# Image network with quantised convolution, spectral mixing and filter layers

A Trainium2 kernel in raw Bass, and a series of changes to it. Each change is traced through the code, then its result is given.

Each of four batches keeps its image in the SBUF buffer `img`, loaded in eight chunks of 16 rows. The scalar engine scales a chunk into `ybuf`, the vector engine clips and rounds it into `qgrid`, and the tensor engine convolves each four-row tile with nine matmuls into one of the four `CONV_BANKS`. The vector engine adds the scaled sums to the image and the scalar engine sums squares, after which transposes, Fourier matmuls, spectral mixing, a pooled filter layer and a last product layer follow. Buffers in `work` are reused from phase to phase. Order between engines comes from semaphores, most of which count up over all batches, some of them started with a credit for buffers that are free at the outset.

## The inputs

The reference program's inputs, by name, type and shape:

~~~text
x: float32 [4, 32, 256, 256]
L0_conv_weight: float32 [32, 32, 3, 3]
L0_conv_bias: float32 [32]
L1_conv_weights1: float32 [32, 32, 32, 32]
L1_conv_weights2: float32 [32, 32, 32, 32]
L2_conv_conv_w: float32 [32, 32]
L2_conv_conv_b: float32 [32]
L3_conv_conv_w: float32 [1152, 201]
L3_conv_bn_gamma: float32 [1152]
L3_conv_bn_beta: float32 [1152]
L3_conv_bn_mean: float32 [1152]
L3_conv_bn_var: float32 [1152]
~~~

## The kernel

This version passes the check below. Parts that the changes do not touch are left out, as marked.

~~~python
import itertools
from contextlib import ExitStack
import concourse.bass as bass
from concourse import mybir
ALU = mybir.AluOpType
ACT = mybir.ActivationFunctionType
AX = mybir.AxisListType
F32 = mybir.dt.float32
BF16 = mybir.dt.bfloat16
F32R = mybir.dt.float32r
ds = bass.ds
B, C, H, W = 4, 32, 256, 256
P = 128
HO, WO = H // 2, W // 2
PW = WO + 2
IMG_N = (HO + 2) * PW
MODES = 32
RT = 4
NT = HO // RT
TILE = RT * WO
NPOOL = 5
KW = 52
TAPS3 = 9
FEAT = C * 3
EPS = 1e-5
NCH, CR = 8, 16
CN = CR * WO
L1PE = NT + 8 + 2
NPAIR = NT // 2
RP = 2 * RT
NBLK = HO // RP
UN = RT * PW
OUTS = [16 * (NT // 4 - (k > 1)) for k in range(4)]
ARENA = 27968
LINKS = 44
ADDS = 8 + 7
NADDS = ADDS * NPAIR
NTWO = 3 * NPAIR
MIX_AT = (0, 1, 2, 3, 8, 1, 0, 8, 2, 3, 8, 1, 4, 5, 6, 7)
MIX_DONE = (1, 0, 4, 2, 3, 7, 5, 6, 9, 8, 11, 10, 12, 14, 13, 15)
MIX_DVE = (1, 4, 7, 9, 11, 14)
MIX_POOL = (0, 2, 3, 5, 6, 8, 10, 12, 13, 15)
FR = RT + 1
FN = FR * PW
NSH = 6
MXR = 3 * 3 * 3 * WO
MXI = MXR // 3
NW5 = 15
FIRST = (20, 21, 24)
EARLY = 32
AHEAD = 2
MAXV = 127.0
MAGIC = 12582912.0
MAX_ROWS = [(i, jj) for i in range(3) for jj in range(3)]
CST = {}
# ... lines 56 to 60 left out
CST_N = _n
def shifts(radius, m, n):
    found = [(d, 2 * d + m - n + radius) for d in (-1, 0, 1)]
    found = [(d, k) for d, k in found if 0 <= k <= 2 * radius]
    return found[0][0], found[0][1], len(found)
def pool_adds(k, n):
    return n if k == 0 else 8 + n - (n >= 3)
def pool_windows(parity):
    return [(i * H // NPOOL - parity + 1) // 2 for i in range(NPOOL)]
def build(nc, x, w0, b0, w2, w2t, b2, mixw, w3a, w3b, bn, cst, out):
    with ExitStack() as ctx:
        def sb(name, n, dt=F32):
            return ctx.enter_context(nc.sbuf_tensor(name, [P, n], dt))
        def sem(name):
            return ctx.enter_context(nc.semaphore(name))
        work_at = -(-nc.sbuf_base // 32) * 32
        work = sb("work", ARENA)
        workr = nc.alloc_sbuf_tensor_at("workr", [P, ARENA], F32R, offset=work_at)
        img = sb("img", IMG_N)
        consts = sb("consts", CST_N)
        w0q = sb("w0q", 288, BF16)
        taps0 = sb("taps0", 9 * P, BF16)
        w2r = sb("w2r", P)
        w2c = sb("w2c", P)
        w5 = [sb(f"w5_{n}", 9 * P, F32R) for n in range(4)]
        bnst = sb("bnst", NT)
        small = sb("small", 288)
        psum = ctx.enter_context(nc.psum_tensor("psum", [P, 8, 512], F32))
        SMALL_BANK = 6
        bn_dram = nc.dram_tensor("bn_dram", (2, 9 * P), F32, kind="Internal").ap()
        mx_dram = nc.dram_tensor("mx_dram", (HO + 1, MXR), F32, kind="Internal").ap()
        grid = img[:, :].rearrange("p (r w) -> p r w", w=PW)
        def rows(r, n, c=1, w=WO):
            return grid[:, ds(r, n), c:c + w]
        def tile4(ap):
            return ap.rearrange("p (r w) -> p r w", w=WO)
        def cs(name, p0=0, p1=P):
            return consts[p0:p1, CST[name][0]:CST[name][1]]
        def wk(off, n, p0=0, p1=P):
            return work[p0:p1, off:off + n]
        used = [0]
        def col(n=1):
            used[0] += n
            assert used[0] <= 288
            return small[:, used[0] - n:used[0]]
# ... lines 106 to 120 left out
        def wkr(off, n):
            return workr[:, off:off + n]
        xa = [wk(4096 * k, 4096) for k in range(2)]
        junk = [wk(8192 + 2048 * k, 2048).bitcast(BF16) for k in range(2)]
        scale_row = wk(12288, 1152)
        w3_raw = [wk(16384 + 1152 * k, 1152) for k in range(2)]
        w0f = wk(18688, 288)
        w3_hi = [wkr(18976 + 1152 * k, 1152) for k in range(2)]
        w3_lo = [wkr(21280 + 1152 * k, 1152) for k in range(2)]
        q16 = work[:, 0:IMG_N // 2].bitcast(BF16)
        qgrid = q16.rearrange("p (r w) -> p r w", w=PW)
        ybuf = [wk(9360 + 2048 * k, 2048) for k in range(2)]
        sqjunk = wk(25920, 1024).bitcast(BF16)
        CONV_BANKS = (6, 7, 0, 1)
        xt = wk(0, 16384)
        dft_a = wk(16384, 4096)
        ostack = wk(16384, 4096)
        rrow = wk(20480, 64)
        lrow = wk(20544, 256)
        spec = wk(20800, C * MODES)
        wr = [wk(at, 1024) for at in (21824, 22848, 23872, 24896, 16384, 17408, 18432, 19456, 26944)]
        mixed = [wk(25920 + 512 * h, 512) for h in range(2)]
# ... lines 143 to 158 left out
        TERMS = ((3, (4, 5)), (1, (6, 7)), (0, (0, 2)), (2, (1, 3)))
        pairs = img[:, :].rearrange("p (t two w) -> p t two w", two=2, w=PW)
        def tap_parts(taps, radius, quads):
            ts = taps.rearrange("p (dy dx n o) -> p dy dx n o", dy=3, dx=3, n=4)
            for m2, m1, n2, n1 in itertools.product(range(2), repeat=4):
                if 2 * m2 + m1 in quads:
                    dy, ky, ny = shifts(radius, m1, n1)
                    dx, kx, nx = shifts(radius, m2, n2)
                    yield (ts[:, dy + 1:dy + 1 + ny, dx + 1:dx + 1 + nx, 2 * n2 + n1, :], slice(64 * m2 + 32 * m1, 64 * m2 + 32 * m1 + 32),
                           slice(ky, ky + 2 * ny - 1, 2), slice(kx, kx + 2 * nx - 1, 2))
        fsp = psum[:, 4:6, :].rearrange("p a n -> p (a n)")[:, 0:25 * C].rearrange("p (ky kx o) -> p ky kx o", ky=5, kx=5)
        def urow(t, i):
            return t[:, UN * i:UN * i + UN].rearrange("p (r w) -> p r w", w=PW)
# ... lines 172 to 188 left out
        s_minmax, s_sums = sem("s_minmax"), sem("s_sums")
        s_mom0, s_mom0ps, s_var0, s_root0 = sem("s_mom0"), sem("s_mom0ps"), sem("s_var0"), sem("s_root0")
        s_amax, s_amaxps, s_adiag, s_adps = sem("s_amax"), sem("s_amaxps"), sem("s_adiag"), sem("s_adps")
        s_bnc, s_bnvar, s_bnroot, s_bnsc, s_bnd, s_bnrow, s_w3 = (
            sem("s_bnc"), sem("s_bnvar"), sem("s_bnroot"), sem("s_bnsc"), sem("s_bnd"), sem("s_bnrow"), sem("s_w3"))
        s_mx0, s_tail, s_guard = sem("s_mx0"), sem("s_tail"), sem("s_guard")
        s_pre, s_link = sem("s_pre"), sem("s_link")
        s_x = [sem(f"s_chunk{e}") for e in range(NCH)]
        s_ab, s_y, s_clip, s_q = sem("s_ab"), sem("s_y"), sem("s_clip"), sem("s_q")
        s_conv0, s_xb, s_x1, s_sq0 = sem("s_conv0"), sem("s_xb"), sem("s_x1"), sem("s_sq0")
        s_gnin, s_gnps, s_ve, s_sd, s_rstd = sem("s_gnin"), sem("s_gnps"), sem("s_ve"), sem("s_sd"), sem("s_rstd")
        s_l1pe, s_l1act, s_l1dve = sem("s_l1pe"), sem("s_l1act"), sem("s_l1dve")
        s_row, s_rowps, s_spec = sem("s_row"), sem("s_rowps"), sem("s_spec")
        s_w = [sem(f"s_mixw{k}") for k in range(9)]
        s_prodv, s_prod, s_mix, s_dup, s_ost, s_gz = sem("s_prodv"), sem("s_prod"), sem("s_mix"), sem("s_dup"), sem("s_ost"), sem("s_gz")
        s_inv, s_inva, s_invd, s_y1, s_x2 = sem("s_inv"), sem("s_inva"), sem("s_invd"), sem("s_y1"), sem("s_x2")
        s_pg, s_filt, s_fdiag, s_fsp, s_fbc, s_taps = (sem("s_pg"), sem("s_filt"), sem("s_fdiag"), sem("s_fsp"),
                                                       sem("s_fbc"), sem("s_taps"))
        s_conv2, s_x3, s_edge = sem("s_conv2"), sem("s_x3"), sem("s_edge")
# ... lines 208 to 219 left out
        s_held, s_res, s_ident = sem("s_held"), sem("s_res"), sem("s_ident")
        def hold(eng, s, value):
            eng.wait_ge(s, value)
            eng.sem_inc(s_held, 1)
        V, A, G, T = nc.vector, nc.scalar, nc.gpsimd, nc.tensor
        sbk = psum[:, SMALL_BANK, :]
        class Chain:
            def __init__(self, eng, s, base):
                self.eng, self.s, self.base, self.n = eng, s, base, 0
            def __call__(self, ins):
                self.n += 1
                ins.then_inc(self.s, 1)
                self.eng.wait_ge(self.s, self.base + self.n)
        def load_maxima(eng, t8, p):
            eng.dma_start(xp[p][64:91, :].bitcast(F32).rearrange("p (r w) -> p r w", w=WO),
                          mx_dram.rearrange("r (n w) -> n r w", w=WO)[:, ds(t8, RP), :]).then_inc(s_odd[p], 16)
        def swapped(d, h):
            return psum[:, (0, 1, 7, 6)[2 * h + d], 256 * h:256 * h + 256]
        def weights_in(b, c):
            k = MIX_AT[c]
            return s_w[k], 16 * (b * MIX_AT.count(k) + MIX_AT[:c + 1].count(k))
        def product(c):
            w2o = wr[MIX_AT[c]].rearrange("p (o m) -> p o m", o=2)
            return w2o, w2o, spec[:, 512 * (c // 8):512 * (c // 8) + 512].unsqueeze(1).to_broadcast([P, 2, 512])
        block = ctx.enter_context(nc.Block())
        @block.sync
        def _(sp):
# ... lines 247 to 261 left out
            for b in range(B):
                def load_chunk(b, e):
                    sp.wait_ge(s_res, b * NT + (4 * e + 4))
                    sp.dma_start(rows(1 + CR * e, CR),
                                 x[b, :, CN * e:CN * (e + 1)].rearrange("p (r w) -> p r w", w=WO)
                                 ).then_inc(s_x[e], 16)
# ... lines 268 to 273 left out
                def load_weights(c):
                    k = MIX_AT[c]
                    sp.dma_start(wr[k], mixw[:, 1024 * c:1024 * c + 1024]).then_inc(s_w[k], 16)
# ... lines 277 to 285 left out
                def load_planes(u8, k):
                    n9 = ds(u8 * PW, 9 * PW)
                    sp.dma_start(a_t[k][0:32, :], img[0:32, n9]).then_inc(s_ab3[k], 16)
                    sp.dma_start(b_t[k][0:32, PW:10 * PW], img[32:64, n9]).then_inc(s_ab3[k], 16)
                    sp.dma_start(a_t[k][64:128, :], img[0:64, n9]).then_inc(s_ab3[k], 16)
                    sp.dma_start(a_t[k][32:64, :], img[64:96, n9]).then_inc(s_ab3[k], 16)
                    sp.dma_start(b_t[k][32:64, PW:10 * PW], img[96:128, n9]).then_inc(s_ab3[k], 16)
                    sp.dma_start(b_t[k][64:128, PW:10 * PW], img[64:128, n9]).then_inc(s_ab3[k], 16)
                def load_pixels(u8, k):
                    for q in range(4):
                        for n in range(4):
                            sp.dma_start(r_t[k][32 * n:32 * n + 32, 9 * PW * q:9 * PW * (q + 1)],
                                         img[32 * q:32 * q + 32, ds(u8 * PW, 9 * PW)]).then_inc(s_inr[k], 16)
                def store(n):
                    hold(sp, s_acc, b * NADDS + (n // 2 * ADDS + pool_adds(n % 2, 8) + 8))
                    sp.dma_start(out[b, :, TILE * n:TILE * n + TILE], acc_t[n % 4]).then_inc(s_out[n % 4], 16)
# ... lines 302 to 329 left out
                for p in range(2):
                    hold(sp, s_ab3[p], b * (96 * (NPAIR // 2)) + 96 * (NPAIR // 2))
                    hold(sp, s_inr[p], b * (256 * (NPAIR // 2)) + 256 * (NPAIR // 2))
            for k in range(4):
                sp.wait_ge(s_out[k], B * OUTS[k] + 1)
            sp.wait_ge(s_tail, 16 + B * 32)
        @block.tensor
        def _(pe):
            def bank(n):
                return psum[:, n, :]
            def image_row(r):
                return img[:, r * PW + 1:r * PW + 1 + WO]
            pe.wait_ge(s_const, 16 * 8)
            pe.wait_ge(s_mom0, 1)
            T.matmul(sbk[:, 0:8], cs("group"), st8, start=True, stop=True).then_inc(s_mom0ps, 1)
            pe.wait_ge(s_amax, 1)
            T.transpose(sbk[0:2, 128:256], amax2, cs("ident")).then_inc(s_amaxps, 1)
            pe.wait_ge(s_adiag, 1)
            T.matmul(sbk[:, 256:258], ones_row[0:2, :], adiag[0:2, :], start=True, stop=True).then_inc(s_adps, 1)
            def group_stats(b, g):
                pe.wait_ge(s_gnin, b * 3 + (g + 1))
                T.matmul(sbk[:, 0:2], cs("group"), mv, start=True, stop=True).then_inc(s_gnps, 1)
            for b in range(B):
                with pe.Fori(0, NCH) as e:
                    for v in range(4):
                        if v == 0:
                            pe.wait_ge(s_q, b * (NCH + 1) + e + 1)
                        if v == 3:
                            pe.wait_ge(s_q, b * (NCH + 1) + e + 2)
                        if v >= 2 and b:
                            pe.wait_ge(s_pd, b * (9 * NT) + 11 + v)
                        pe.wait_ge(s_x1, b * NT + e * 4 + (v + 1))
                        for s in range(9):
                            mm = T.matmul(bank(CONV_BANKS[v]), taps0[:, P * s:P * s + P],
                                          qgrid[:, ds(e * CR + (v * RT + s // 3), RT), s % 3:s % 3 + WO],
                                          start=(s == 0), stop=(s == 8))
                        mm.then_inc(s_conv0, 1)
                pe.wait_ge(s_x1, b * NT + (NT + 4))
                pe.wait_ge(s_w5, 16 * NW5)
                for g in range(NT):
                    if g >= 4:
                        pe.wait_ge((s_l1act, s_l1dve)[g % 2], b * (22, 18)[g % 2] + (g // 2 - 1))
                    for r in range(RT):
                        mm = T.transpose(bank(2 + g % 4)[:, P * r:P * r + P], image_row(RT * g + r + 1), cs("ident"))
                    mm.then_inc(s_l1pe, 1)
                dw = cs("dftw").rearrange("p (m f) -> p m f", m=2)
                hc = cs("dfth").rearrange("p (m s k) -> p m s k", m=2, s=2)
                av = dft_a.rearrange("p (m c s l) -> p m c s l", m=2, c=C, s=2)
                def across_rows(h):
                    pe.wait_ge(s_l1act, b * 22 + (18 + 4 * h))
                    pe.wait_ge(s_l1dve, b * 18 + 18)
                    for m1 in range(2):
                        for s in range(2):
                            mm = T.matmul(bank(h), hc[:, m1, s, :], av[:, m1, 16 * h:16 * h + 16, s, :],
                                          start=(m1 + s == 0), stop=(m1 + s == 2))
                    mm.then_inc(s_l1pe, 1)
# ... lines 386 to 408 left out
                def across_halves(i, h):
                    for d in range(2):
                        mm = T.matmul(swapped(d, h), cs("twice")[:, P * d:P * d + P],
                                      mixed[i][:, 256 * h:256 * h + 256], start=(i == 0), stop=(i == 1))
                    return mm
# ... lines 414 to 442 left out
                T.matmul(sbk[:, 0:25], w2r[:, :], pg, start=True, stop=True)
                T.matmul(sbk[:, 32:33], w2r[:, :], pb, start=True, stop=True).then_inc(s_filt, 1)
                pe.wait_ge(s_fdiag, b + 1)
                for at, n in ((0, 512), (512, 288)):
# ... lines 447 to 466 left out
                for g in range(NT):
                    if g % 4 == 0:
                        pe.wait_ge(s_gn3, b * NCH + (g // 4 + 1))
                    if g >= 4:
                        pe.wait_ge(s_mxr, b * NT + (g - 3))
# ... lines 472 to 482 left out
                def features(j, v):
                    p, k = divmod(v, 2)
                    hi, lo = (t[k].rearrange("p (r w) -> p r w", w=PW)[:, 1:FR, 1:WO + 1] for t in (gh, gl))
                    pe.wait_ge(s_gl, b * NT + j * 4 + (v + 1))
                    pe.wait_ge(s_shh, b * (4 * NT) + j * 16 + (4 * v + 4))
                    pe.wait_ge(s_shl, b * (2 * NT) + j * 8 + (2 * v + 2))
                    return ((0, hi, P), (0, lo, P), (1, hi, P), (2, ys[k], P), (3, xs[p][k], 93))
                def product(m, n, terms, parts):
                    for i in parts:
                        wt, ft, kr = terms[i]
                        mm = T.matmul(bank(m % 6), w5[wt][0:kr, P * n:P * n + P], ft[0:kr], start=(i == 0), stop=(i == 4))
                    return mm
                def tile(j, v, first=False):
# ... lines 496 to 498 left out
                    for n in range(9):
                        m = 9 * v + n
                        if first and m == 5:
                            pe.wait_ge(s_mxz, b * 8 + 8)
                            pe.wait_ge(s_mxl, b * 4 + 4)
                        pe.wait_ge(s_pd, b * (9 * NT) + j * 36 + (m + 13))
                        product(m, n, terms, range(5)).then_inc(s_y3, 1)
                tile(0, 0, first=True)
# ... lines 507 to 512 left out
        def _(act):
# ... lines 514 to 519 left out
            for b in range(B):
                for i in range(4):
                    act.wait_ge(s_xa[i % 2], b * 32 + (16 * (i // 2) + 16))
                    act.wait_ge(s_ident, b * 4 + (i + 1))
                    A.activation(junk[0], xa[i % 2], ACT.Identity, accum_out=sm[:, ds(b * 4 + i, 1)]).then_inc(s_ident, 1)
                    act.wait_ge(s_sums, b * 4 + (i + 2))
                    A.activation(junk[1], xa[i % 2], ACT.Square, accum_out=sq[:, ds(b * 4 + i, 1)]).then_inc(s_sums, 1)
            act.wait_ge(s_w3, 2)
            act.wait_ge(s_tail, 16)
# ... lines 529 to 532 left out
            def root(b, g):
                act.wait_ge(s_ve, b * 3 + (g + 1))
                A.activation(sd, ve, ACT.Sqrt, scale=-1.0).then_inc(s_sd, 1)
            for b in range(B):
                act.wait_ge(s_ab, 1)
                if b:
                    act.wait_ge(s_fmax, b * NT)
                def to_grid(e):
                    act.wait_ge(s_x[e], b * 16 + 16)
                    if e >= 2:
                        act.wait_ge(s_q, b * (NCH + 1) + (e - 1))
                    A.activation(tile4(ybuf[e % 2]), rows(1 + CR * e, CR), ACT.Identity,
                                 bias=o0[:, b:b + 1], scale=a0[:, b:b + 1]).then_inc(s_y, 1)
                def add_bias(e):
                    chunk = rows(1 + CR * e, CR)
                    A.activation(chunk, chunk, ACT.Identity, bias=b0c, scale=1.0).then_inc(s_xb, 1)
                def squares0(e):
                    act.wait_ge(s_x1, b * NT + (4 * e + 8))
                    if b + e:
                        act.wait_ge(s_sq0, b * NCH + e)
                    A.activation(tile4(sqjunk), rows(1 + CR * e, CR), ACT.Square, accum_out=sq2[:, 8 + e:9 + e]).then_inc(s_sq0, 1)
                for e in range(3):
                    to_grid(e)
                    add_bias(e)
                for e in range(NCH):
                    if e + 3 < NCH:
                        to_grid(e + 3)
                        add_bias(e + 3)
                    squares0(e)
                with act.Fori(0, NT // 4) as j:
                    for k in range(2):
                        act.wait_ge(s_l1pe, b * L1PE + j * 4 + (2 * k + 1))
                        A.copy(xt.rearrange("p (m r) -> p m r", r=HO)[:, :, ds(j * (4 * RT) + 2 * RT * k, RT)],
                               psum[:, 2 + 2 * k, :].rearrange("p (r m) -> p m r", r=RT)).then_inc(s_l1act, 1)
                for g, turn in ((0, 1), (2, 3), (4, 5), (5, 7), (6, 8), (7, 9)):
                    act.wait_ge(s_l1pe, b * L1PE + (NT + turn))
                    at = 2048 * (g // 2 % 2) + 1024 * (g // 4) + 512 * (g % 2)
                    A.copy(dft_a[:, at:at + 512], psum[:, 2 + g % 4, :]).then_inc(s_l1act, 1)
                    if g == 0:
                        root(b, 0)
# ... lines 573 to 578 left out
                for g in range(16):
                    act.wait_ge(s_inv, b * 16 + (g + 1))
                    A.copy(gsp[0:64, :, 0:64].rearrange("p r (m o) -> p o m r", m=2)[:, 2 * g:2 * g + 2, :, :],
                           psum[0:64, 2 + g % 4, :].rearrange("p (o m r) -> p o m r", o=2, m=2)).then_inc(s_inva, 1)
                def sums1(n, t0, tiles):
                    act.wait_ge(s_x2, b * NT + (t0 + tiles))
                    src = rows(RT * t0 + 1, RT * tiles)
                    dst = unused[:, 0:TILE * tiles].rearrange("p (r w) -> p r w", w=WO)
                    act.wait_ge(s_sum1, b * 18 + (2 * n + 1))
                    A.activation(dst, src, ACT.Identity, accum_out=sm2[:, n + 7:n + 8]).then_inc(s_sum1, 1)
                    act.wait_ge(s_sum1, b * 18 + (2 * n + 2))
                    A.activation(dst, src, ACT.Square, accum_out=sq2[:, n + 7:n + 8]).then_inc(s_sum1, 1)
                for n in range(7):
                    sums1(n, 4 * n, 4)
                for n in range(2):
                    sums1(7 + n, 28 + 2 * n, 2)
                root(b, 1)
                def high2(j, p, free=True):
                    for h in range(2):
                        act.wait_ge(s_u, b * (4 * NBLK) + j * 8 + (4 * p + 2 * h + 2))
                        if free:
                            act.wait_ge(s_conv2, b * (4 * NBLK) + j * 8 + (4 * p + 2 * h - 6))
                        half = slice(2 * UN * h, 2 * UN * h + 2 * UN)
                        A.activation(uh[p][:, half], ut[p][:, half], ACT.Identity, scale=(0.5 if h == 0 else 1.0)
                                     ).then_inc(s_uh, 1)
                def copy_third(j, p):
                    blk = 2 * j + p
                    act.wait_ge(s_conv2, b * (4 * NBLK) + (4 * blk + 2))
                    act.wait_ge(s_mid, b * (2 * NBLK) + (2 * blk + 4))
                    A.copy(third, psum[:, 6 + p, :]).then_inc(s_third, 1)
                def squares(blk):
                    act.wait_ge(s_edge, b * NBLK + (blk + 1))
                    act.wait_ge(s_sum2, b * (2 * NBLK) + 2 * blk + 1)
                    A.activation(unused[:, 0:2 * TILE].rearrange("p (r w) -> p r w", w=WO), rows(8 * blk + 1, RP), ACT.Square,
                                 accum_out=sq2[:, blk:blk + 1]).then_inc(s_sum2, 2)
                def sums(j, p):
                    blk = 2 * j + p
                    act.wait_ge(s_edge, b * NBLK + (blk + 1))
                    r8 = rows(8 * blk + 1, RP)
                    act.wait_ge(s_sum2, b * (2 * NBLK) + 2 * blk + 1)
                    A.activation(unused[:, 0:2 * TILE].rearrange("p (r w) -> p r w", w=WO), r8, ACT.Identity,
                                 accum_out=sm2[:, ds(blk, 1)]).then_inc(s_sum2, 1)
                    act.wait_ge(s_sum2, b * (2 * NBLK) + 2 * blk + 2)
                    A.activation(unused[:, 0:2 * TILE].rearrange("p (r w) -> p r w", w=WO), r8, ACT.Square,
                                 accum_out=sq2[:, ds(blk, 1)]).then_inc(s_sum2, 1)
                act.wait_ge(s_x2, b * NT + NT)
                high2(0, 0, free=False)
                act.wait_ge(s_fsp, b + 1)
                act.wait_ge(s_clear, b + 1)
                for dst, q, ky, kx in tap_parts(taps2[:, 0:9 * P], 2, (2, 3)):
                    A.activation(dst[q], fsp[q, ky, kx, :], ACT.Identity, scale=rstd[q, :]).then_inc(s_fbc, 1)
                high2(0, 1, free=False)
                copy_third(0, 0)
# ... lines 632 to 665 left out
                def shifted(j, p, k):
                    act.wait_ge(s_ab3[p], b * (96 * (NPAIR // 2)) + j * 96 + 96)
                    act.wait_ge(s_gl, b * NT + j * 4 + (2 * p + k))
                    at = RT * k * PW
                    A.copy(fps[0:64, :], b_t[p][0:64, at:at + FN]).then_inc(s_b0, 1)
                    A.copy(fps[64:128, :], b_t[p][64:128, PW + at - 1:PW + at - 1 + FN]).then_inc(s_b0, 1)
                def high(j, p, k, free=True):
                    act.wait_ge(s_fmax, b * NT + j * 4 + (2 * p + k + 1))
                    if free:
                        act.wait_ge(s_y3, b * (9 * NT) + j * 36 + (18 * p + 9 * k - 9))
                    A.copy(gh[k], fps).then_inc(s_gh, 1)
                def sides(t):
                    g = t.bitcast(F32).rearrange("p (r w) -> p r w", w=PW)
                    return g[32:64, 1:FR, 0:WO], g[96:128, 0:RT, 1:WO + 1]
                def side_high(j, p, k):
                    act.wait_ge(s_gh, b * NT + j * 4 + (2 * p + k + 1))
                    left, up = sides(gh[k])
                    for dst in (xs[p][k], ys[k]):
                        A.copy(tile4(dst[0:32, :]), left).then_inc(s_shh, 1)
                        A.copy(tile4(dst[32:64, :]), up).then_inc(s_shh, 1)
                def side_low(j, p, k):
                    act.wait_ge(s_gl, b * NT + j * 4 + (2 * p + k + 1))
                    left, up = sides(gl[k])
                    A.copy(tile4(ys[k][64:96, :]), left).then_inc(s_shl, 1)
                    A.copy(tile4(ys[k][96:128, :]), up).then_inc(s_shl, 1)
                def restore(j, v):
                    act.wait_ge(s_out[v % 4], b * OUTS[v % 4] + j * 16 + (16 * (v // 4) + 1))
                    A.activation(tile4(acc_t[v % 4]), rows(j * (4 * RT) + (v * RT + 1), RT),
                                 ACT.Identity, bias=mom[:, 0:1], scale=std).then_inc(s_res, 1)
                def prepare(k):
                    shifted(0, 0, k)
                    high(0, 0, k, free=False)
                    side_high(0, 0, k)
                    side_low(0, 0, k)
# ... lines 700 to 706 left out
                for k in range(2):
                    restore(0, k)
                def step(j, p, more=True):
                    jn, pn = (j, 1) if p == 0 else (j + 1, 0)
                    if more:
# ... lines 712 to 729 left out
        def _(pool):
# ... lines 731 to 734 left out
            G.memset(zero[:, :], 0.0).then_inc(s_fill, 1)
            G.memset(taps0[:, :], 0.0).then_inc(s_fill, 1)
            pool.wait_ge(s_bnsc, 1)
            pool.dma_start(bn_dram.rearrange("r (p n) -> p r n", n=TAPS3), bnsc.rearrange("p (r n) -> p r n", n=TAPS3)
# ... lines 739 to 768 left out
            for b in range(B):
# ... lines 770 to 789 left out
                with pool.Fori(0, NT // 4) as j:
                    for v in range(4):
                        p, k = divmod(v, 2)
                        for n in range(1, 9):
# ... lines 794 to 798 left out
                            else:
                                if k == 1 and n == 4:
                                    pool.wait_ge(s_two, b * NTWO + j * 6 + (3 * p + 6))
                                else:
                                    pool.wait_ge(s_pd, b * (9 * NT) + j * 36 + (9 * v + n + 19))
                                pool.wait_ge(s_acc, b * NADDS + j * (2 * ADDS) + (p * ADDS + pool_adds(k, n) + 7))
                            G.tensor_tensor(acc_t[v], acc_t[v], pd_t[(9 * v + n) % 6], ALU.add).then_inc(s_acc, 1)
                for v in (2, 3):
                    pool.wait_ge(s_acc, b * NADDS + (NADDS - ADDS + pool_adds(v % 2, 8) + 8))
                    pool.dma_start(out[b, :, (NT - 4 + v) * TILE:(NT - 3 + v) * TILE], acc_t[v]).then_inc(s_tail, 16)
        @block.vector
        def _(v):
            pre = Chain(v, s_pre, 0)
            v.sem_inc(s_two, 3)
            v.sem_inc(s_pd, 18)
            v.sem_inc(s_x3, 4)
            v.sem_inc(s_mid, 4)
            v.sem_inc(s_ul, 4)
            v.sem_inc(s_x1, 4)
            def rsqrt(link, r, var, root, t):
                link(V.reciprocal(r, root))
                link(V.tensor_tensor(t, r, r, ALU.mult))
                link(V.tensor_tensor(t, t, var, ALU.mult))
                link(V.tensor_scalar(t, t, -0.5, 1.5, ALU.mult, ALU.add))
                link(V.tensor_tensor(r, r, t, ALU.mult))
            v.wait_ge(s_bnc, 16)
            gamma, beta, mean, var = (bnc[:, TAPS3 * r:TAPS3 * r + TAPS3] for r in range(4))
            scale, bias = bnsc[:, 0:TAPS3], bnsc[:, TAPS3:2 * TAPS3]
            V.tensor_scalar(bnv, var, EPS, None, ALU.add).then_inc(s_bnvar, 1)
            v.wait_ge(s_bnroot, 1)
            rsqrt(pre, scale, bnv, bnr, bnt)
# ... lines 830 to 834 left out
            for b in range(B):
                for i in range(4):
                    v.wait_ge(s_xa[i % 2], b * 32 + (16 * (i // 2) + 16))
                    V.tensor_reduce(mx[:, ds(b * 4 + i, 1)], xa[i % 2], AX.X, ALU.max)
                    V.tensor_reduce(mn[:, ds(b * 4 + i, 1)], xa[i % 2], AX.X, ALU.min).then_inc(s_minmax, 1)
            v.wait_ge(s_minmax, 2 + 16)
            v.wait_ge(s_sums, 2 + 16)
            v.wait_ge(s_const, 16 * 8)
            v.wait_ge(s_fill, 4)
            def by_batch(ap):
                return ap.rearrange("p (b i) -> p b i", i=4)
            pre(V.tensor_reduce(tmp4, by_batch(mx), AX.X, ALU.max))
            pre(V.tensor_reduce(tmp5, by_batch(mn), AX.X, ALU.min))
            pre(V.tensor_reduce(st8[:, 0:4], by_batch(sm), AX.X, ALU.add))
            V.tensor_reduce(st8[:, 4:8], by_batch(sq), AX.X, ALU.add).then_inc(s_mom0, 1)
            v.wait_ge(s_mom0ps, 1)
            pre(V.tensor_copy(mu0, sbk[:, 0:4]))
            pre(V.tensor_tensor(ve0, mu0, mu0, ALU.mult))
            pre(V.tensor_tensor(ve0, sbk[:, 4:8], ve0, ALU.subtract))
            V.tensor_scalar(ve0, ve0, 0.0, EPS, ALU.max, ALU.add).then_inc(s_var0, 1)
            v.wait_ge(s_root0, 1)
            rsqrt(pre, rs0, ve0, sd0, a0)
# ... lines 857 to 860 left out
            pre(V.tensor_reduce(amax2[:, 0:1], tmp4, AX.X, ALU.max))
            V.tensor_reduce(amax2[:, 1:2], w0f, AX.X, ALU.max, apply_absolute_value=True).then_inc(s_amax, 1)
            v.wait_ge(s_amaxps, 1)
            pre(V.tensor_reduce(tmp1[0:2, :], sbk[0:2, 128:256], AX.X, ALU.max))
            V.tensor_scalar(adiag[0:2, :], cs("ident", 0, 2)[:, 0:2], tmp1[0:2, :], None, ALU.mult).then_inc(s_adiag, 1)
            v.wait_ge(s_adps, 1)
            pre(V.tensor_copy(amax2, sbk[:, 256:258]))
# ... lines 868 to 878 left out
            wq = w0q[:, :].rearrange("p (ky kx o) -> p ky kx o", ky=3, kx=3)
            for dst, q, ky, kx in tap_parts(taps0[:, :], 1, range(4)):
                ins = V.tensor_copy(dst[q], wq[q, ky, kx, :])
            pre(ins)
            V.memset(sm2[:, 16:17], 0.0)
            pre(V.memset(sq2[:, 16:17], EPS * HO * WO))
            v.wait_ge(s_mx0, 16)
            for b in range(B):
                link = Chain(v, s_link, b * LINKS)
                def norm_start(g):
                    if g == 0:
                        link(V.tensor_reduce(mv[:, 0:1], bnst[:, 0:NT], AX.X, ALU.add))
                        v.wait_ge(s_sq0, b * NCH + NCH)
                        V.tensor_reduce(mv[:, 1:2], sq2[:, 8:17], AX.X, ALU.add).then_inc(s_gnin, 1)
                    else:
                        V.tensor_reduce(mv, small_sums[:, :, (7 if g == 1 else 0):17], AX.X, ALU.add).then_inc(s_gnin, 1)
                def norm_var(g):
                    v.wait_ge(s_gnps, b * 3 + (g + 1))
                    link(V.tensor_copy(mom, sbk[:, 0:2]))
                    link(V.scalar_tensor_tensor(out=tmp1, in0=mom[:, 0:1], scalar=mom[:, 0:1], in1=mom[:, 1:2],
                                                op0=ALU.mult, op1=ALU.subtract))
                    V.tensor_scalar(ve, tmp1, 4.0, -4.0 * EPS, ALU.mult, ALU.min).then_inc(s_ve, 1)
                def norm_root(g):
                    v.wait_ge(s_sd, b * 3 + (g + 1))
                    link(V.reciprocal(nmr, sd))
                    link(V.scalar_tensor_tensor(out=tmp1, in0=nmr, scalar=nmr[:, 0:1], in1=ve, op0=ALU.mult, op1=ALU.mult))
                    link(V.scalar_tensor_tensor(out=rstd, in0=tmp1, scalar=3.0, in1=nmr, op0=ALU.add, op1=ALU.mult))
                def group_norm(g):
                    norm_start(g)
                    norm_var(g)
                    norm_root(g)
                V.memset(qgrid[:, (HO + 1 if b else 0):HO + 2:HO + 1, :], 0.0)
                V.memset(qgrid[:, (1 + AHEAD * CR if b else 1):HO + 1, 0:PW:PW - 1], 0.0)
                def quantise(e, b=b):
                    v.wait_ge(s_y, b * NCH + (e + 1))
                    V.tensor_scalar(ybuf[e % 2], ybuf[e % 2], MAXV, -MAXV, ALU.min, ALU.max).then_inc(s_clip, 1)
                    v.wait_ge(s_clip, b * NCH + (e + 1))
                    V.tensor_scalar(qgrid[:, 1 + CR * e:1 + CR * (e + 1), 1:WO + 1], tile4(ybuf[e % 2]),
                                    MAGIC, MAGIC, ALU.add, ALU.subtract).then_inc(s_q, 1)
                for e in range(AHEAD if b else 0, 3):
                    quantise(e)
                for e in range(NCH):
                    v.wait_ge(s_xb, b * NCH + (e + 1))
                    for n in range(4 * e, 4 * e + 4):
                        r = rows(n * RT + 1, RT)
                        v.wait_ge(s_conv0, b * NT + (n + 1))
                        V.scalar_tensor_tensor(out=r, in0=tile4(psum[:, CONV_BANKS[n % 4], :]), scalar=cscale, in1=r,
                                               op0=ALU.mult, op1=ALU.add, accum_out=bnst[:, n:n + 1]).then_inc(s_x1, 1)
                    if e + 3 < NCH:
                        quantise(e + 3)
                        if e + 3 == NCH - 1:
                            v.sem_inc(s_q, 1)
                hold(v, s_acc, b * NADDS + 8)
                hold(v, s_w5, 16 * NW5)
                with v.Fori(0, NT // 4) as j:
                    for k in range(2):
                        v.wait_ge(s_l1pe, b * L1PE + j * 4 + (2 * k + 2))
                        V.tensor_copy(xt.rearrange("p (m r) -> p m r", r=HO)[:, :, ds(j * (4 * RT) + (2 * RT * k + RT), RT)],
                                      psum[:, 3 + 2 * k, :].rearrange("p (r m) -> p m r", r=RT)).then_inc(s_l1dve, 1)
                def spectrum_rows(g, turn):
                    v.wait_ge(s_l1pe, b * L1PE + (NT + turn))
                    at = 2048 * (g // 2) + 512
                    V.tensor_copy(dft_a[:, at:at + 512], psum[:, 2 + g, :]).then_inc(s_l1dve, 1)
                norm_start(0)
                norm_var(0)
                norm_root(0)
                link(V.tensor_tensor(tmp1, mom[:, 0:1], rstd, ALU.mult))
                link(V.tensor_scalar(lrow[0:C, 0:128], ones_row[0:C, :], rstd[0:C, :], None, ALU.mult))
                V.tensor_scalar(lrow[0:C, 128:256], cs("dcmask", 0, C), tmp1[0:C, :], None, ALU.mult).then_inc(s_row, 1)
                spectrum_rows(1, 2)
                spectrum_rows(3, 4)
                v.wait_ge(s_rowps, b + 1)
                link(V.tensor_copy(rrow, sbk[:, 64:128]))
                def spectrum(h):
                    v.wait_ge(s_l1pe, b * L1PE + (NT + 6 + 4 * h))
                    sp3 = spec[:, 512 * h:512 * h + 512].rearrange("p (l c) -> p c l", c=16)
                    link(V.tensor_tensor(sp3, psum[:, h, :].rearrange("p (c l) -> p c l", l=MODES),
                                         rrow[:, 16 * h:16 * h + 16].unsqueeze(2).to_broadcast([P, 16, MODES]), ALU.mult))
                    V.tensor_tensor(sp3[:, :, 0], sp3[:, :, 0], rrow[:, C + 16 * h:C + 16 * h + 16], ALU.subtract
                                    ).then_inc(s_spec, 1)
                for n, c in enumerate(MIX_DONE):
# ... lines 960 to 968 left out
                    V.tensor_reduce(mixed[c // 8][:, 64 * (c % 8):64 * (c % 8) + 64],
                                    wr[MIX_AT[c]].rearrange("p (n i) -> p n i", i=16), AX.X, ALU.add).then_inc(s_mix, 1)
                v.wait_ge(s_dup, b * 2 + 2)
                for d in range(2):
# ... lines 973 to 987 left out
                def add_wave(j, k):
                    r = rows(j * (8 * RT) + (k * RT + 1), RT)
                    v.wait_ge(s_y1, b * NT + (j * 8 + (k + 1)))
                    V.tensor_tensor(r, tile4(psum[:, 2 + k % 4, :]), r, ALU.add).then_inc(s_x2, 1)
                def pool_width(j, l):
                    v.wait_ge(s_x2, b * NT + (j * 8 + 8))
                    return V.tensor_reduce(win[:, ds(j * 32 + HO * l, 32)],
                                           grid[:, ds(j * 32 + 1, 32), 1 + even[l]:1 + odd[l] + KW // 2], AX.X, ALU.add)
# ... lines 996 to 1013 left out
                def pool_height(q, kk, h0):
                    return V.tensor_reduce(p25[q, 5 * kk:5 * kk + 5], wins[q, :, h0:h0 + KW // 2], AX.X, ALU.add)
# ... lines 1016 to 1025 left out
                V.tensor_tensor(pb, mq, rstd, ALU.mult)
                V.tensor_scalar(pg, p25, rstd, None, ALU.mult).then_inc(s_pg, 1)
                def low2(j, p, halves=(0, 1)):
                    for h in halves:
# ... lines 1030 to 1054 left out
                def split_taps(k):
                    link(V.tensor_copy(hi[k], raw[k]))
                    V.tensor_tensor(lo[k], raw[k], hi[k].bitcast(F32), ALU.subtract).then_inc(s_taps, 1)
# ... lines 1058 to 1117 left out
                def record_low(mq, r1, turn):
                    v.wait_ge(s_mxz, b * 8 + 4 * turn)
                    V.tensor_tensor(mzq[0:r1, 1, :, 1:3, :], mq[0:r1], mzq[0:r1, 0, :, 1:3, :].bitcast(F32), ALU.subtract
                                    ).then_inc(s_mxl, 1)
                    V.tensor_tensor(mzq[0:r1, 1, :, 0, 1:WO], mq[0:r1, :, 1, 0:WO - 1],
                                    mzq[0:r1, 0, :, 0, 1:WO].bitcast(F32), ALU.subtract).then_inc(s_mxl, 1)
                def front(j, p, k, step):
# ... lines 1125 to 1129 left out
                    if step == 1:
                        v.wait_ge(s_half, base + 1)
                        V.tensor_tensor(fps, fps, a_t[p][:, at:at + FN], ALU.max).then_inc(s_fmax, 1)
                    if step == 2:
                        v.wait_ge(s_gh, base + 1)
                        V.tensor_tensor(gl[k], fps, gh[k].bitcast(F32), ALU.subtract).then_inc(s_gl, 1)
                for n in range(NT):
# ... lines 1137 to 1142 left out
                    if n in FIRST:
                        front(0, 0, 0, FIRST.index(n))
                def pair(j, p, more=True, first=False, ahead=False):
                    rv = r_t[p].rearrange("p (q r w) -> p q r w", q=4, w=PW)
                    v.wait_ge(s_inr[p], b * (128 * NPAIR) + j * 256 + 256)
                    for m in range(18):
# ... lines 1149 to 1161 left out
                        V.scalar_tensor_tensor(
                            out=tile4(pd_t[m % 6]), in0=tile4(psum[:, m % 6, :]), scalar=0.0,
                            in1=rv[:, q, y0:y0 + RT, x0:x0 + WO], op0=ALU.max, op1=ALU.mult).then_inc(s_pd, 1)
                        if m == 14:
                            v.wait_ge(s_pd, b * (9 * NT) + j * 36 + (18 * p + 32))
                            V.tensor_tensor(pd_t[13 % 6], pd_t[12 % 6], pd_t[13 % 6], ALU.add).then_inc(s_two, 1)
                        if n == 2:
                            v.wait_ge(s_pd, b * (9 * NT) + j * 36 + (18 * p + 9 * k + 20))
                            two = pd_t[(9 * k + 1) % 6]
                            V.tensor_tensor(two, pd_t[(9 * k) % 6], two, ALU.add).then_inc(s_two, 1)
# ... lines 1172 to 1195 left out
def _tables():
    import numpy as np
    t = np.zeros((P, CST_N), np.float64)
    def put(name, a):
        t[0:a.shape[0], CST[name][0]:CST[name][1]] = a
# ... lines 1201 to 1216 left out
    put("phase", np.concatenate([np.tile(even, (64, 1)), np.tile(odd, (64, 1))]))
# ... lines 1218 to 1220 left out
    put("idftw", np.tile(np.concatenate([np.cos(a), np.sin(a)]), (2, 1)))
# ... lines 1222 to 1246 left out
def kernel(x, L0_conv_weight, L0_conv_bias, L1_conv_weights1, L1_conv_weights2, L2_conv_conv_w, L2_conv_conv_b,
# ... lines 1248 to 1251 left out
    def tiled(a, n):
        return np.tile(np.asarray(a), n)
    xj = np.asarray(x).reshape(B, C, HO, 2, WO, 2).transpose(0, 5, 3, 1, 2, 4).reshape(B, P, HO * WO)
    w0 = np.tile(np.asarray(L0_conv_weight).transpose(1, 2, 3, 0).reshape(C, 9 * C), (4, 1))
    w2 = np.tile(np.asarray(L2_conv_conv_w).transpose(1, 0), (4, 4))
    w2t = np.tile(np.asarray(L2_conv_conv_w), (1, 4))
    b0 = np.tile(np.asarray(L0_conv_bias).reshape(C, 1), (4, 1))
    b2 = np.tile(np.asarray(L2_conv_conv_b).reshape(C, 1), (4, 1))
    mw = np.concatenate([np.asarray(L1_conv_weights1), np.asarray(L1_conv_weights2)], 2)
    mw = mw.reshape(2, 16, 2, 16, 2 * MODES, MODES).transpose(2, 4, 0, 3, 5, 1).reshape(P, 16 * C * MODES)
    def columns(a):
        return a.reshape(a.shape[0], C, TAPS3, 2, 2).transpose(0, 2, 4, 3, 1).reshape(a.shape[0], -1)
# ... lines 1264 to 1272 left out
    for name, a in ins.items():
        a = np.ascontiguousarray(a)
        arrays[f"in_{name}"] = a
        args.append(nc.dram_tensor(f"in_{name}", a.shape, mybir.dt.from_np(a.dtype), kind="ExternalInput").ap())
    args.append(nc.dram_tensor("out_x", (B, P, HO * WO), F32, kind="ExternalOutput").ap())
# ... lines 1278 to 1281 left out
~~~

## The check

Each version is built for the chip and then run in the instruction-level simulator with its race detector on. The run must end, and the outputs must be finite and agree with the reference within bounds. A version can fail by a data race (a PSUM bank conflict among them), a semaphore race, a deadlock, NaN or inf, wrong values, a read of memory that it has not written, or a refusal by the build. The simulator fills memory that was never written with NaN and refuses most reads of bytes that still belong to an earlier tile.

## Change 1, to the kernel above

~~~diff
--- before.py
+++ after.py
@@ -130,7 +130,7 @@
         q16 = work[:, 0:IMG_N // 2].bitcast(BF16)
         qgrid = q16.rearrange("p (r w) -> p r w", w=PW)
         ybuf = [wk(9360 + 2048 * k, 2048) for k in range(2)]
-        sqjunk = wk(25920, 1024).bitcast(BF16)
+        sqjunk = wk(14300, 2048)
         CONV_BANKS = (6, 7, 0, 1)
         xt = wk(0, 16384)
         dft_a = wk(16384, 4096)
@@ -814,7 +814,7 @@
             v.sem_inc(s_x3, 4)
             v.sem_inc(s_mid, 4)
             v.sem_inc(s_ul, 4)
-            v.sem_inc(s_x1, 4)
+            v.sem_inc(s_x1, 2)
             def rsqrt(link, r, var, root, t):
                 link(V.reciprocal(r, root))
                 link(V.tensor_tensor(t, r, r, ALU.mult))
~~~

The change moves `sqjunk` to a 2048-word fp32 buffer at word 14300 of `work` and lowers the vector engine's opening credit on `s_x1` from 4 to 2. Two things are to be checked: whether every `s_x1` wait, including those in `squares0` and before the transposes, is reachable with the new credit, and whether writes to `sqjunk` are ordered against the vector engine's writes to `xt`.

`v.sem_inc(s_x1, 2)` runs once, and after it each of a batch's 32 residual additions raises `s_x1` by 1. Batch 0 therefore ends at 34. The convolution's waits, `b * NT + e * 4 + (v + 1)`, ask for at most 32, and so does `squares0(6)`. But `squares0(7)` asks for 4 * 7 + 8 = 36, and `pe.wait_ge(s_x1, b * NT + (NT + 4))` asks for 36 as well.

The two missing increments belong to batch 1's tiles. The vector engine has gone on to its `xt` loop, where it waits for `s_l1pe` to reach 2. `s_l1pe` is raised by transposes that stand behind the tensor engine's wait for 36. The tensor engine waits for the vector engine and the vector engine for the tensor engine, with the scalar engine parked in `squares0(7)`.

`sqjunk` covers words 14300 to 16347, inside `xt`. The vector engine awaits `s_sq0` only in `norm_start(0)`, after that loop, so its first `xt` writes would race with `squares0(7)`. The deadlock comes first, since both writers stand behind 36.

Verdict: it deadlocks.

Result: the version deadlocked.

~~~text
DeadlockException: Deadlock detected!
simulate(): machine quiescent with 5 timeline(s) still parked — deadlock:
  Core 0: DVE waits for PE, PE waits for DVE.
  The program has branches, so an instruction said to be still to come may never run.
  Core 0: DVE is stuck at I-19916 (FusedRegOps, just before kernel.py:936): s_l1pe (Sem147) is 0 and must be >= 2. PE I-2825 (Matmult, kernel.py:373) would add 1, but comes 4 instructions after I-2821, where PE is stuck; 167 more instructions would add to it.
  Core 0: PE is stuck at I-2821 (EventSemaphore, just before kernel.py:373): s_x1 (Sem140) is 34 and must be >= 36. DVE I-15172 (TensorScalarPtr, kernel.py:925) would add 1, but comes 634 instructions after I-19916, where DVE is stuck; 95 more instructions would add to it.
[cut]
~~~

## Change 2, to the kernel above

This one passes the check and is taken as given; later changes start from it.

~~~diff
--- before.py
+++ after.py
@@ -32,7 +32,7 @@
 UN = RT * PW
 OUTS = [16 * (NT // 4 - (k > 1)) for k in range(4)]
 ARENA = 27968
-LINKS = 44
+LINKS = 78
 ADDS = 8 + 7
 NADDS = ADDS * NPAIR
 NTWO = 3 * NPAIR
@@ -83,7 +83,7 @@
         w2r = sb("w2r", P)
         w2c = sb("w2c", P)
         w5 = [sb(f"w5_{n}", 9 * P, F32R) for n in range(4)]
-        bnst = sb("bnst", NT)
+        bnst = sb("bnst", NT * 6)
         small = sb("small", 288)
         psum = ctx.enter_context(nc.psum_tensor("psum", [P, 8, 512], F32))
         SMALL_BANK = 6
@@ -130,7 +130,7 @@
         q16 = work[:, 0:IMG_N // 2].bitcast(BF16)
         qgrid = q16.rearrange("p (r w) -> p r w", w=PW)
         ybuf = [wk(9360 + 2048 * k, 2048) for k in range(2)]
-        sqjunk = wk(25920, 1024).bitcast(BF16)
+        tb = [wk(14300 + 512 * k, 512) for k in range(2)]
         CONV_BANKS = (6, 7, 0, 1)
         xt = wk(0, 16384)
         dft_a = wk(16384, 4096)
@@ -195,7 +195,7 @@
         s_pre, s_link = sem("s_pre"), sem("s_link")
         s_x = [sem(f"s_chunk{e}") for e in range(NCH)]
         s_ab, s_y, s_clip, s_q = sem("s_ab"), sem("s_y"), sem("s_clip"), sem("s_q")
-        s_conv0, s_xb, s_x1, s_sq0 = sem("s_conv0"), sem("s_xb"), sem("s_x1"), sem("s_sq0")
+        s_conv0, s_t0, s_x1 = sem("s_conv0"), sem("s_t0"), sem("s_x1")
         s_gnin, s_gnps, s_ve, s_sd, s_rstd = sem("s_gnin"), sem("s_gnps"), sem("s_ve"), sem("s_sd"), sem("s_rstd")
         s_l1pe, s_l1act, s_l1dve = sem("s_l1pe"), sem("s_l1act"), sem("s_l1dve")
         s_row, s_rowps, s_spec = sem("s_row"), sem("s_rowps"), sem("s_spec")
@@ -339,6 +339,7 @@
                 return psum[:, n, :]
             def image_row(r):
                 return img[:, r * PW + 1:r * PW + 1 + WO]
+            pe.sem_inc(s_t0, 4)
             pe.wait_ge(s_const, 16 * 8)
             pe.wait_ge(s_mom0, 1)
             T.matmul(sbk[:, 0:8], cs("group"), st8, start=True, stop=True).then_inc(s_mom0ps, 1)
@@ -364,7 +365,7 @@
                                           qgrid[:, ds(e * CR + (v * RT + s // 3), RT), s % 3:s % 3 + WO],
                                           start=(s == 0), stop=(s == 8))
                         mm.then_inc(s_conv0, 1)
-                pe.wait_ge(s_x1, b * NT + (NT + 4))
+                pe.wait_ge(s_x1, b * NT + (NT + 2))
                 pe.wait_ge(s_w5, 16 * NW5)
                 for g in range(NT):
                     if g >= 4:
@@ -543,22 +544,15 @@
                         act.wait_ge(s_q, b * (NCH + 1) + (e - 1))
                     A.activation(tile4(ybuf[e % 2]), rows(1 + CR * e, CR), ACT.Identity,
                                  bias=o0[:, b:b + 1], scale=a0[:, b:b + 1]).then_inc(s_y, 1)
-                def add_bias(e):
-                    chunk = rows(1 + CR * e, CR)
-                    A.activation(chunk, chunk, ACT.Identity, bias=b0c, scale=1.0).then_inc(s_xb, 1)
-                def squares0(e):
-                    act.wait_ge(s_x1, b * NT + (4 * e + 8))
-                    if b + e:
-                        act.wait_ge(s_sq0, b * NCH + e)
-                    A.activation(tile4(sqjunk), rows(1 + CR * e, CR), ACT.Square, accum_out=sq2[:, 8 + e:9 + e]).then_inc(s_sq0, 1)
                 for e in range(3):
                     to_grid(e)
-                    add_bias(e)
                 for e in range(NCH):
+                    for v in range(4):
+                        act.wait_ge(s_conv0, b * NT + (4 * e + v + 1))
+                        act.wait_ge(s_x1, b * NT + (4 * e + v + 1))
+                        A.activation(tb[v % 2], psum[:, CONV_BANKS[v], :], ACT.Identity, bias=b0c, scale=cscale).then_inc(s_t0, 1)
                     if e + 3 < NCH:
                         to_grid(e + 3)
-                        add_bias(e + 3)
-                    squares0(e)
                 with act.Fori(0, NT // 4) as j:
                     for k in range(2):
                         act.wait_ge(s_l1pe, b * L1PE + j * 4 + (2 * k + 1))
@@ -814,7 +808,7 @@
             v.sem_inc(s_x3, 4)
             v.sem_inc(s_mid, 4)
             v.sem_inc(s_ul, 4)
-            v.sem_inc(s_x1, 4)
+            v.sem_inc(s_x1, 2)
             def rsqrt(link, r, var, root, t):
                 link(V.reciprocal(r, root))
                 link(V.tensor_tensor(t, r, r, ALU.mult))
@@ -887,9 +881,11 @@
                 link = Chain(v, s_link, b * LINKS)
                 def norm_start(g):
                     if g == 0:
-                        link(V.tensor_reduce(mv[:, 0:1], bnst[:, 0:NT], AX.X, ALU.add))
-                        v.wait_ge(s_sq0, b * NCH + NCH)
-                        V.tensor_reduce(mv[:, 1:2], sq2[:, 8:17], AX.X, ALU.add).then_inc(s_gnin, 1)
+                        link(V.bn_aggr(mv, bnst[:, :]))
+                        link(V.tensor_scalar(tmp1, mv[:, 1:2], EPS, None, ALU.add))
+                        link(V.scalar_tensor_tensor(out=mv[:, 1:2], in0=mv[:, 0:1], scalar=mv[:, 0:1], in1=tmp1,
+                                                    op0=ALU.mult, op1=ALU.add))
+                        V.tensor_scalar(mv, mv, float(HO * WO), None, ALU.mult).then_inc(s_gnin, 1)
                     else:
                         V.tensor_reduce(mv, small_sums[:, :, (7 if g == 1 else 0):17], AX.X, ALU.add).then_inc(s_gnin, 1)
                 def norm_var(g):
@@ -918,18 +914,20 @@
                 for e in range(AHEAD if b else 0, 3):
                     quantise(e)
                 for e in range(NCH):
-                    v.wait_ge(s_xb, b * NCH + (e + 1))
                     for n in range(4 * e, 4 * e + 4):
                         r = rows(n * RT + 1, RT)
-                        v.wait_ge(s_conv0, b * NT + (n + 1))
-                        V.scalar_tensor_tensor(out=r, in0=tile4(psum[:, CONV_BANKS[n % 4], :]), scalar=cscale, in1=r,
-                                               op0=ALU.mult, op1=ALU.add, accum_out=bnst[:, n:n + 1]).then_inc(s_x1, 1)
+                        v.wait_ge(s_t0, b * NT + (n + 5))
+                        V.tensor_tensor(r, tile4(tb[n % 2]), r, ALU.add).then_inc(s_x1, 1)
+                        v.wait_ge(s_x1, b * NT + (n + 3))
+                        V.bn_stats(bnst[:, 6 * n:6 * n + 6], r).then_inc(s_link, 1)
                     if e + 3 < NCH:
                         quantise(e + 3)
                         if e + 3 == NCH - 1:
                             v.sem_inc(s_q, 1)
                 hold(v, s_acc, b * NADDS + 8)
                 hold(v, s_w5, 16 * NW5)
+                link.n += NT
+                hold(v, s_link, link.base + link.n)
                 with v.Fori(0, NT // 4) as j:
                     for k in range(2):
                         v.wait_ge(s_l1pe, b * L1PE + j * 4 + (2 * k + 2))
~~~

## Change 3, on top of change 2

~~~diff
--- before.py
+++ after.py
@@ -350,6 +350,9 @@
             def group_stats(b, g):
                 pe.wait_ge(s_gnin, b * 3 + (g + 1))
                 T.matmul(sbk[:, 0:2], cs("group"), mv, start=True, stop=True).then_inc(s_gnps, 1)
+            def keep_clock(n, k):
+                for _ in range(n):
+                    T.matmul(bank(k), taps0[:, 0:P], taps0[:, 0:512], start=True, stop=True)
             for b in range(B):
                 with pe.Fori(0, NCH) as e:
                     for v in range(4):
@@ -365,7 +368,7 @@
                                           qgrid[:, ds(e * CR + (v * RT + s // 3), RT), s % 3:s % 3 + WO],
                                           start=(s == 0), stop=(s == 8))
                         mm.then_inc(s_conv0, 1)
-                pe.wait_ge(s_x1, b * NT + (NT + 2))
+                pe.wait_ge(s_x1, b * NT + (NT + 4))
                 pe.wait_ge(s_w5, 16 * NW5)
                 for g in range(NT):
                     if g >= 4:
@@ -373,6 +376,7 @@
                     for r in range(RT):
                         mm = T.transpose(bank(2 + g % 4)[:, P * r:P * r + P], image_row(RT * g + r + 1), cs("ident"))
                     mm.then_inc(s_l1pe, 1)
+                keep_clock(4, 0)
                 dw = cs("dftw").rearrange("p (m f) -> p m f", m=2)
                 hc = cs("dfth").rearrange("p (m s k) -> p m s k", m=2, s=2)
                 av = dft_a.rearrange("p (m c s l) -> p m c s l", m=2, c=C, s=2)
~~~

The change adds four matmuls from `taps0` into bank 0 after the row transposes, through `keep_clock`, and raises the tensor engine's `s_x1` wait before those transposes from `NT + 2` to `NT + 4`. Two things are to be checked: whether bank 0 holds nothing still needed when `keep_clock` writes it, and whether `s_x1` can reach the new value with the increments available by then.

Bank 0 is `CONV_BANKS[2]`. The scalar engine copies its sums into `tb[0]` before the vector engine's addition raises `s_x1`, so nothing in the bank is needed once all 32 additions are counted. The transposes fill `bank(2 + g % 4)`, banks 2 to 5. `across_rows(0)` later opens bank 0 afresh with `start=(m1 + s == 0)`, and the Trainium skill's page "TensorE: Matmul & The Clock Gate" states that matmuls start and complete in program order. The extra matmuls destroy nothing.

In the version it starts from, `v.sem_inc(s_x1, 2)` gives the credit and `V.tensor_tensor(r, tile4(tb[n % 2]), r, ALU.add)` adds 32 per batch. Batch 0 ends at 2 + 32 = 34, while the new wait asks for 0 + 32 + 4 = 36.

The next increments are batch 1's additions. Before them the vector engine must pass its `xt` loop, which waits for `s_l1pe` at 2. The transposes that raise `s_l1pe` stand behind the tensor engine's wait for 36. The scalar engine waits for `s_l1pe` at 1 too. Neither side can move, and `keep_clock` is never reached.

Verdict: it deadlocks.

Result: the version deadlocked.

~~~text
DeadlockException: Deadlock detected!
simulate(): machine quiescent with 5 timeline(s) still parked — deadlock:
  Core 0: PE waits for DVE, DVE waits for PE.
  The program has branches, so an instruction said to be still to come may never run.
  Core 0: PE is stuck at I-2822 (EventSemaphore, just before kernel.py:377): s_x1 (Sem140) is 34 and must be >= 36. DVE I-15506 (TensorTensor, kernel.py:924) would add 1, but comes 634 instructions after I-20434, where DVE is stuck; 95 more instructions would add to it.
  Core 0: DVE is stuck at I-20434 (FusedRegOps, just before kernel.py:938): s_l1pe (Sem146) is 0 and must be >= 2. PE I-2826 (Matmult, kernel.py:377) would add 1, but comes 4 instructions after I-2822, where PE is stuck; 167 more instructions would add to it.
[cut]
~~~

## Change 4, on top of change 2

~~~diff
--- before.py
+++ after.py
@@ -357,9 +357,9 @@
                             pe.wait_ge(s_q, b * (NCH + 1) + e + 1)
                         if v == 3:
                             pe.wait_ge(s_q, b * (NCH + 1) + e + 2)
-                        if v >= 2 and b:
-                            pe.wait_ge(s_pd, b * (9 * NT) + 11 + v)
-                        pe.wait_ge(s_x1, b * NT + e * 4 + (v + 1))
+                        if v == 2 and b:
+                            pe.wait_ge(s_pd, b * (9 * NT) + 18)
+                        pe.wait_ge(s_t0, b * NT + e * 4 + (v + 1))
                         for s in range(9):
                             mm = T.matmul(bank(CONV_BANKS[v]), taps0[:, P * s:P * s + P],
                                           qgrid[:, ds(e * CR + (v * RT + s // 3), RT), s % 3:s % 3 + WO],
~~~

The change makes the tensor engine's convolution wait on `s_t0` in place of `s_x1`, and replaces two `s_pd` waits by one for 18 at `v == 2`. Two things are to be checked: whether the `s_t0` count ensures that a tile's bank has been read before it is overwritten, and whether the `s_pd` wait is reachable and covers banks 0 and 1 for both later tiles.

`pe.sem_inc(s_t0, 4)` gives a credit of 4, and each scalar-engine copy from a bank into `tb` adds 1, 32 per batch. Tile t's wait for `b * NT` + t + 1 therefore means t - 3 copies of this batch, tiles 0 to t - 4. `CONV_BANKS[v]` was last filled by tile t - 4, and that copy is its only convolution reader, so the bank is empty. The copy of tile t - 4 itself needs `s_conv0` and `s_x1` at t - 3, which the credit and tiles before t supply, so no circle forms. For t below 4 the credit and earlier batches suffice. The matmuls' input `qgrid` remains ordered by the `s_q` waits.

`v.sem_inc(s_pd, 18)` is the opening credit, and `pair` raises `s_pd` 18 times for each of 16 pairs, 288 = 9 * NT per batch. Entering batch b the total reaches 288b + 18, exactly the wait, and the matmuls behind those products precede batch b on the tensor engine. Products read bank `m % 6`, so banks 0 and 1 were last read at m = 12 and m = 13 of the final pair, both counted. The `v == 3` matmuls stand behind the same wait in the tensor engine's stream.

Verdict: it passes the check.

Result: the version passed the check.
